# A change to a kernel

A Trainium2 kernel in Tile. Each change is traced through the code before it is run; then its result is given, and at the end why.

## The inputs

The reference program's inputs, by name, type and shape:

~~~text
L0_attn_x: float32 [16, 512, 128]
L0_attn_Wq: float32 [128, 128]
L0_attn_Wk: float32 [128, 32]
L0_attn_Wv: float32 [128, 32]
L0_attn_Wo: float32 [128, 128]
L0_ffn_Win: float32 [128, 64]
L0_ffn_bin_: float32 [64]
L0_ffn_W1: float32 [64, 16]
L0_ffn_b1: float32 [64, 16]
L0_ffn_W2: float32 [64, 16]
L0_ffn_b2: float32 [64]
L0_ffn_Wout: float32 [64, 128]
L0_ffn_bout: float32 [128]
L1_attn_W_toP: float32 [128, 64]
L1_attn_W_U: float32 [128, 64, 4]
L1_attn_W_F: float32 [128, 64]
L1_attn_W_V: float32 [64, 4]
L1_attn_W_lam: float32 [64, 64]
L1_attn_B_mat: float32 [64, 64]
L1_attn_C_mat: float32 [64, 64]
L1_attn_W_fromP: float32 [64, 128]
L1_ffn_gate_w: float32 [8, 128]
L1_ffn_w1: float32 [8, 128, 512]
L1_ffn_w2: float32 [8, 512, 128]
~~~

## The kernel

This version passes the check below.

~~~python
from contextlib import ExitStack
import concourse.bass as bass
import concourse.tile as tile
from concourse import mybir
from concourse.masks import make_causal_mask, make_identity
from concourse._compat import with_exitstack
F32 = mybir.dt.float32
U32 = mybir.dt.uint32
BF16 = mybir.dt.bfloat16
AF = mybir.ActivationFunctionType
ALU = mybir.AluOpType
AX = mybir.AxisListType
P = 128
S = 512
NT = S // P
D = 128
M = 64
HALF = 8
HD = 8
NR = 4
NG = 4
NH = NR * NG
NQP = 10
MXR = 96
E = 8
F = 512
NF = F // P
CAP = 128
EPS = 1e-5
NEG = -1.0e30
@with_exitstack
def tile_macaron(
    ctx: ExitStack,
    tc: tile.TileContext,
    x_in, wq_in, wk_in, wv_in, wo_in,
    win_in, bin_in, kw1_in, kb1_in, kw2_in, kb2_in, wout_in, bout_in,
    wtop_in, wu_in, wf_in, wvv_in, wlam_in, bmat_in, cmat_in, wfrom_in,
    gate_in, mw1_in, mw2_in,
    rope_in, rows_in,
    out,
):
    nc = tc.nc
    B = x_in.shape[0]
    PSUM = bass.MemoryType.PSUM
    const = ctx.enter_context(tc.tile_pool(name="const", bufs=1))
    x = []
    for b in range(B):
        xt = const.tile([P, NT, D], F32, name=f"x{b}")
        nc.sync.dma_start(out=xt, in_=x_in[b].rearrange("(c p) d -> p c d", p=P))
        x.append(xt)
    xnd = [tc.dram_tile([S, D], F32, name=f"xnd{b}") for b in range(B)]
    ident = const.tile([P, P], F32, name="ident")
    make_identity(nc, ident)
    mhalf = const.tile([P, NT], F32, name="mhalf")
    nc.gpsimd.memset(mhalf, -0.5)
    gate_sb = const.tile([E, D], F32, name="gate_sb")
    nc.scalar.dma_start(out=gate_sb, in_=gate_in)
    gateT = const.tile([D, E], F32, name="gateT")
    scores = const.tile([P, NT, B, E], F32, name="scores")
    probs = const.tile([P, NT, B * E], F32, name="probs")
    tokT = const.tile([CAP, B * E], F32, name="tokT")
    tokI = const.tile([CAP, B * E], U32, name="tokI")
    gainT = const.tile([CAP, B * E], F32, name="gainT")
    def layernorm(small, xt, dst):
        st = small.tile([P, NT, 6], F32, name="ln_st")
        mv = small.tile([P, NT, 2], F32, name="ln_mv")
        for c in range(NT):
            nc.vector.bn_stats(out=st[:, c, :], in_=xt[:, c, :])
        for c in range(NT):
            nc.vector.bn_aggr(out=mv[:, c, :], in_=st[:, c, :])
        ve = small.tile([P, NT], F32, name="ln_ve")
        nc.vector.tensor_scalar_add(ve, mv[:, :, 1], EPS)
        rstd = small.tile([P, NT], F32, name="ln_rstd")
        nc.gpsimd.tensor_tensor(rstd, ve, mhalf, ALU.pow)
        for c in range(NT):
            nc.vector.tensor_scalar(
                dst[:, c, :], xt[:, c, :], mv[:, c, 0:1], rstd[:, c : c + 1],
                ALU.subtract, ALU.mult,
            )
    def transposed(psum, tag, src, dst, copy):
        ps = psum.tile([P, NT, P], F32, name="ps_t", tag=tag)
        for c in range(NT):
            nc.tensor.transpose(ps[:, c, :], src[:, c, :], ident)
        copy(dst, ps.rearrange("p c q -> p (c q)"))
    def gate_scores(psum, tag, xnT, b):
        ps = psum.tile([P, NT, E], F32, name="ps_g", tag=tag)
        for c in range(NT):
            nc.tensor.matmul(ps[:, c, :], lhsT=xnT[:, bass.ts(c, P)], rhs=gateT, start=True, stop=True)
        nc.vector.tensor_copy(scores[:, :, b, :], ps)
    with ExitStack() as ph:
        cst = ph.enter_context(tc.tile_pool(name="p1_const", bufs=1))
        small = ph.enter_context(tc.tile_pool(name="p1_small", bufs=4))
        w2p = ph.enter_context(tc.tile_pool(name="p1_w2", bufs=2))
        w1p = ph.enter_context(tc.tile_pool(name="p1_w1", bufs=1))
        vap = ph.enter_context(tc.tile_pool(name="p1_va", bufs=3))
        hp = ph.enter_context(tc.tile_pool(name="p1_h", bufs=4))
        ptp = ph.enter_context(tc.tile_pool(name="p1_pt", bufs=2))
        mm = ph.enter_context(tc.tile_pool(name="p1_mm", bufs=2, space=PSUM))
        avp = ph.enter_context(tc.tile_pool(name="p1_av", bufs=1, space=PSUM))
        kap = ph.enter_context(tc.tile_pool(name="p1_ka", bufs=1, space=PSUM))
        scp = ph.enter_context(tc.tile_pool(name="p1_sc", bufs=2, space=PSUM))
        stp = ph.enter_context(tc.tile_pool(name="p1_st", bufs=2, space=PSUM))
        win = cst.tile([D, 2, M], F32, name="win")
        binc = cst.tile([P, 1], F32, name="binc")
        kw1 = cst.tile([P, HALF], F32, name="kw1")
        kb1 = cst.tile([P, HALF], F32, name="kb1")
        kw2 = cst.tile([P, HALF], F32, name="kw2")
        for a in range(2):
            rows = slice(a * M, (a + 1) * M)
            cols = slice(a * HALF, (a + 1) * HALF)
            nc.scalar.dma_start(out=win[:, a, :], in_=win_in)
            nc.scalar.dma_start(out=binc[rows, :], in_=bin_in.unsqueeze(1))
            nc.scalar.dma_start(out=kw1[rows, :], in_=kw1_in[:, cols])
            nc.scalar.dma_start(out=kb1[rows, :], in_=kb1_in[:, cols])
            nc.scalar.dma_start(out=kw2[rows, :], in_=kw2_in[:, cols])
        kb2 = cst.tile([M, 1], F32, name="kb2")
        nc.scalar.dma_start(out=kb2, in_=kb2_in.unsqueeze(1))
        wout = cst.tile([P, D], F32, name="wout")
        for a in range(2):
            nc.scalar.dma_start(out=wout[a * M : (a + 1) * M, :], in_=wout_in)
        bout = cst.tile([1, D], F32, name="bout")
        nc.scalar.dma_start(out=bout, in_=bout_in.unsqueeze(0))
        rbias = cst.tile([P, HALF], F32, name="rbias")
        nc.vector.scalar_tensor_tensor(rbias, in0=kw1, scalar=binc, in1=kb1, op0=ALU.mult, op1=ALU.add)
        w2w = cst.tile([P, HALF, D], F32, name="w2w")
        for u in range(HALF):
            nc.vector.tensor_scalar(w2w[:, u, :], wout, kw2[:, u : u + 1], 0.5, ALU.mult, ALU.mult)
        ones = cst.tile([1, P], F32, name="ones1")
        nc.gpsimd.memset(ones, 1.0)
        kcr = cst.tile([1, D], F32, name="kcr")
        kcst = cst.tile([P, NT, D], F32, name="kcst")
        KR = NR * HD
        wq = cst.tile([D, NH, HD], F32, name="wq")
        nc.scalar.dma_start(out=wq, in_=wq_in.rearrange("k (h d) -> k h d", d=HD))
        wk = cst.tile([D, 2, NR, HD], F32, name="wk")
        nc.scalar.dma_start(out=wk[:, 0, :, :], in_=wk_in.rearrange("k (h d) -> k h d", d=HD))
        wv = cst.tile([D, KR], F32, name="wv")
        nc.scalar.dma_start(out=wv, in_=wv_in)
        wo = cst.tile([D, D], F32, name="wo")
        nc.scalar.dma_start(out=wo, in_=wo_in)
        rope = cst.tile([P, 2, S], F32, name="rope")
        nc.scalar.dma_start(out=rope, in_=rope_in)
        hh = HD // 2
        wqr = cst.tile([D, NH, HD], F32, name="wqr")
        nc.vector.tensor_copy(wqr[:, :, 0:hh], wq[:, :, hh:HD])
        nc.vector.tensor_copy(wqr[:, :, hh:HD], wq[:, :, 0:hh])
        nc.vector.tensor_copy(wk[:, 1, :, 0:hh], wk[:, 0, :, hh:HD])
        nc.vector.tensor_copy(wk[:, 1, :, hh:HD], wk[:, 0, :, 0:hh])
        identb = cst.tile([P, P], BF16, name="identb")
        make_identity(nc, identb)
        causal = cst.tile([P, P], BF16, name="causal")
        make_causal_mask(nc, causal, NEG)
        QP, KP = [], []
        for i in range(NQP):
            t = cst.tile([P, NG, S], BF16, name=f"qp{i}")
            nc.gpsimd.memset(t[MXR - 32 : MXR, :, :], 0.0)
            QP.append(t)
        for i in range(3):
            t = cst.tile([P, NR, S], BF16, name=f"kp{i}")
            nc.vector.memset(t[MXR - 32 : MXR, :, :], 0.0)
            nc.vector.memset(t[MXR : MXR + 3, :, :], 1.0)
            KP.append(t)
        ROWS = slice(0, MXR + 3)
        def packed(b):
            return [QP[(NR * b + r) % NQP] for r in range(NR)], KP[b % 3]
        psg = mm.tile([D, E], F32, name="ps_gate", tag="mm")
        nc.tensor.transpose(psg, gate_sb, ident[0:E, 0:E])
        nc.vector.tensor_copy(gateT, psg)
        psc = mm.tile([1, D], F32, name="ps_kc", tag="mm")
        nc.tensor.matmul(psc, lhsT=kb2, rhs=wout[0:M, :], start=True, stop=True)
        nc.vector.tensor_add(kcr, psc, bout)
        psc = mm.tile([P, D], F32, name="ps_kc2", tag="mm")
        nc.tensor.matmul(psc, lhsT=ones, rhs=kcr, start=True, stop=True)
        for c in range(NT):
            nc.vector.tensor_scalar_mul(kcst[:, c, :], psc, 0.5)
        def norm(xt):
            st = small.tile([P, NT, 6], F32, name="ln_st")
            mv = small.tile([P, NT, 2], F32, name="ln_mv")
            for c in range(NT):
                nc.vector.bn_stats(out=st[:, c, :], in_=xt[:, c, :])
            yield
            for c in range(NT):
                nc.vector.bn_aggr(out=mv[:, c, :], in_=st[:, c, :])
            rstd = small.tile([P, NT], F32, name="ln_rstd")
            nc.vector.tensor_scalar_add(rstd, mv[:, :, 1], EPS)
            nc.gpsimd.tensor_tensor(rstd, rstd, mhalf, ALU.pow)
            yield
            yield
            xl = w2p.tile([P, NT, D], F32, name="kan_x")
            for c in range(NT):
                nc.vector.tensor_scalar(xl[:, c, :], xt[:, c, :], mv[:, c, 0:1], rstd[:, c : c + 1],
                                        ALU.subtract, ALU.mult)
            yield
            yield
            xT = yield from turned(xl, "kan_xT", w2p)
            return xl, xT
        def turned(src, name, pool):
            ps = mm.tile([P, NT, P], F32, name="ps_t", tag="mm")
            for c in range(NT):
                nc.tensor.transpose(ps[:, c, :], src[:, c, :], ident)
            yield
            dst = pool.tile([P, S], F32, name=name)
            nc.scalar.copy(dst, ps.rearrange("p c q -> p (c q)"))
            yield
            return dst
        def kan(b):
            _, xT = yield from norm(x[b])
            nc.gpsimd.tensor_tensor(x[b], x[b], kcst, ALU.add)
            ps = mm.tile([P, S], F32, name="ps_s", tag="mm")
            nc.tensor.matmul(ps, lhsT=win.rearrange("d a m -> d (a m)"), rhs=xT, start=True, stop=True)
            yield
            sk = w2p.tile([P, S], F32, name="kan_s")
            nc.scalar.copy(sk, ps)
            yield
            po = kap.tile([P, NT, D], F32, name="ps_ko")
            for u in range(HALF):
                h = hp.tile([P, S], F32, name="kan_h")
                nc.scalar.activation(h, sk, AF.Relu, bias=rbias[:, u : u + 1], scale=kw1[:, u : u + 1])
                yield
                for c in range(NT):
                    nc.tensor.matmul(po[:, c, :], lhsT=h[:, bass.ts(c, P)], rhs=w2w[:, u, :],
                                     start=(u == 0 and c == 0), stop=(u == HALF - 1), skip_group_check=True)
                yield
            nc.vector.tensor_add(x[b], po, x[b])
            yield
        def parts(src, r, dst, copies):
            copies(dst[:, 0, :], src)
            yield
            nc.gpsimd.tensor_tensor(r, src, dst[:, 0, :], ALU.subtract)
            yield
            copies(dst[:, 1, :], r)
            yield
            nc.gpsimd.tensor_tensor(dst[:, 2, :], r, dst[:, 1, :], ALU.subtract)
            yield
        def pack(to, scr, rows, first):
            for i in range(3):
                for j in range(3):
                    w = scr[i if first else j][rows]
                    k = (i * 3 + j) * HD
                    nc.sync.dma_start(out=to[k : k + HD, :, :], in_=w.rearrange("(h d) t -> d h t", d=HD))
        def attn_in(b, st):
            _, xT = yield from norm(x[b])
            pk = mm.tile([2 * KR, S], F32, name="ps_pk", tag="mm")
            nc.tensor.matmul(pk, lhsT=wk.rearrange("k w h d -> k (w h d)"), rhs=xT, start=True, stop=True)
            yield
            ka = w1p.tile([KR, S], F32, name="rope_ka")
            nc.vector.tensor_mul(ka, pk[0:KR, :], rope[0:KR, 0, :])
            kb = w1p.tile([KR, S], F32, name="rope_kb")
            nc.vector.tensor_mul(kb, pk[KR : 2 * KR, :], rope[KR : 2 * KR, 1, :])
            pa = mm.tile([P, S], F32, name="ps_pa", tag="mm")
            nc.tensor.matmul(pa, lhsT=wq.rearrange("k h d -> k (h d)"), rhs=xT, start=True, stop=True)
            yield
            k = w1p.tile([KR, S], F32, name="k")
            nc.gpsimd.tensor_tensor(k, ka, kb, ALU.add)
            ta = w1p.tile([P, S], F32, name="rope_a")
            nc.vector.tensor_mul(ta, pa, rope[:, 0, :])
            pb = mm.tile([P, S], F32, name="ps_pb", tag="mm")
            nc.tensor.matmul(pb, lhsT=wqr.rearrange("k h d -> k (h d)"), rhs=xT, start=True, stop=True)
            yield
            tb = w1p.tile([P, S], F32, name="rope_b")
            nc.vector.tensor_mul(tb, pb, rope[:, 1, :])
            pv = mm.tile([P, NT, KR], F32, name="ps_v", tag="mm")
            for c in range(NT):
                nc.tensor.matmul(pv[:, c, :], lhsT=xT[:, bass.ts(c, P)], rhs=wv, start=True, stop=True)
            yield
            q = w1p.tile([P, S], F32, name="q")
            nc.gpsimd.tensor_tensor(q, ta, tb, ALU.add)
            kpart = w1p.tile([KR, 3, S], BF16, name="kpart")
            kp_steps = parts(k, ka, kpart, nc.gpsimd.tensor_copy)
            step(kp_steps)
            va = vap.tile([P, NT, NR, 32], F32, name="va")
            nc.gpsimd.memset(va[:, :, :, HD:32], 0.0)
            nc.gpsimd.memset(va[:, :, :, HD : HD + 1], 1.0)
            nc.vector.tensor_copy(va[:, :, :, 0:HD], pv.rearrange("p c (r d) -> p c r d", d=HD))
            st["va"] = va
            yield
            qpart = w1p.tile([P, 3, S], BF16, name="qpart")
            qp_steps = parts(q, ta, qpart, nc.scalar.copy)
            while step(qp_steps):
                step(kp_steps)
                yield
            run(kp_steps)
            qp, kp = packed(b)
            scr = tc.dram_tile([3, KR, S], BF16, name=f"ks{b}")
            nc.sync.dma_start(out=scr.rearrange("i p t -> p i t"), in_=kpart)
            pack(kp, scr, slice(0, KR), False)
            scr = tc.dram_tile([3, P, S], BF16, name=f"qs{b}")
            nc.sync.dma_start(out=scr.rearrange("i p t -> p i t"), in_=qpart)
            for r in range(NR):
                while taken[0] < NR * b + r - NQP + 1:
                    yield
                pack(qp[r], scr, slice(32 * r, 32 * r + 32), True)
            yield
        def stage_in(b, st):
            yield from kan(b)
            yield from attn_in(b, st)
        BANKS = [(3, (0,)), (3, (1,)), (3, (2,)), (3, (3,)), (2, (0,)), (2, (1,)), (2, (2,)), (2, (3,)),
                 (1, (0, 1)), (1, (2, 3)), (0, (0, 1, 2, 3))]
        def in_bank(ps, gs):
            return ps.rearrange("p (u w) -> p u w", w=S // len(gs))
        def maxima(b, st):
            qp, kp = packed(b)
            for half in range(2):
                mneg = w2p.tile([P, NT, NH // 2], F32, name="mneg")
                for r in (2 * half, 2 * half + 1):
                    for c, gs in BANKS:
                        n = (c + 1) * P
                        v = in_bank(scp.tile([P, S], F32, name="ps_sc"), gs)
                        nc.tensor.matmul(v[:, :, n - P : n], lhsT=identb,
                                         rhs=causal.unsqueeze(1).to_broadcast([P, len(gs), P]),
                                         start=True, stop=False, skip_group_check=True)
                        for u, g in enumerate(gs):
                            nc.tensor.matmul(v[:, u, 0:n], lhsT=qp[r][0 : 9 * HD, g, bass.ts(c, P)],
                                             rhs=kp[0 : 9 * HD, r, 0:n],
                                             start=False, stop=(u == len(gs) - 1), skip_group_check=True)
                        h = (r % 2) * NG + gs[0]
                        nc.vector.tensor_reduce(mneg[:, c, h : h + len(gs)], v[:, :, 0:n], AX.X, ALU.max, negate=True)
                        yield
                max_rows(b, half, mneg)
        def max_rows(b, half, mneg):
            H2 = NH // 2
            ms = w2p.tile([P, NT, 3, H2], BF16, name="ms")
            r = w2p.tile([P, NT, H2], F32, name="ms_r")
            nc.vector.tensor_copy(ms[:, :, 0, :], mneg)
            nc.vector.tensor_sub(r, mneg, ms[:, :, 0, :])
            nc.vector.tensor_copy(ms[:, :, 1, :], r)
            nc.vector.tensor_sub(ms[:, :, 2, :], r, ms[:, :, 1, :])
            pm = mm.tile([3 * H2, NT, P], BF16, name="ps_m", tag="mm")
            for c in range(NT):
                nc.tensor.transpose(pm[:, c, :], ms[:, c, :, :].rearrange("p i h -> p (i h)"), identb)
            mr = w2p.tile([3 * H2, S], BF16, name="mr")
            nc.vector.tensor_copy(mr, pm.rearrange("p c q -> p (c q)"))
            scr = tc.dram_tile([3, H2, S], BF16, name=f"ms{b}_{half}")
            nc.sync.dma_start(out=scr.rearrange("i h t -> (i h) t"), in_=mr)
            for k in range(2):
                nc.sync.dma_start(out=packed(b)[0][2 * half + k][MXR : MXR + 3, :, :],
                                  in_=scr[:, k * NG : (k + 1) * NG, :])
        OFF = [0, 512, 896, 1152]
        def weights(b, st):
            qp, kp = packed(b)
            st["pt"] = {}
            for r in range(NR):
                pt = ptp.tile([P, NG, 1280], F32, name="pt")
                st["pt"][r] = pt
                for c, gs in BANKS:
                    c = NT - 1 - c
                    n = S - c * P
                    v = in_bank(stp.tile([P, S], F32, name="ps_st"), gs)
                    for u, g in enumerate(gs):
                        nc.tensor.matmul(v[:, u, 0:n], lhsT=kp[ROWS, r, bass.ts(c, P)],
                                         rhs=qp[r][ROWS, g, c * P : S], start=True, stop=True)
                    o = pt[:, gs[0] : gs[0] + len(gs), OFF[c] : OFF[c] + n]
                    nc.scalar.activation(o, v[:, :, 0:n], AF.Exp, scale=HD ** -0.5)
                    dg = o[:, :, 0:P]
                    nc.gpsimd.affine_select(out=dg, in_=dg, compare_op=ALU.is_ge, fill=0.0, base=0,
                                            pattern=[[0, len(gs)], [1, P]], channel_multiplier=-1)
                    if c == NT - 1:
                        taken[0] = NR * b + r + 1
                    yield
        def outputs(b, st, r):
            pt, va, y = st["pt"].pop(r), st["va"], st["y"]
            yield
            yield
            po = avp.tile([P, S], F32, name="ps_av")
            for c in range(NT):
                n = S - c * P
                for g in range(NG):
                    nc.tensor.matmul(po[32 * g : 32 * g + 32, c * P : S], lhsT=va[:, c, r, :],
                                     rhs=pt[:, g, OFF[c] : OFF[c] + n], start=(c == 0), stop=(c == NT - 1))
                yield
            oT = w2p.tile([P, NT, P], F32, name="oT")
            nc.scalar.copy(oT.rearrange("p c q -> p (c q)"), po)
            yield
            pq = mm.tile([P, NT, NG, 32], F32, name="ps_oq", tag="mm")
            for c in range(NT):
                nc.tensor.transpose(pq[:, c, :, :].rearrange("p r w -> p (r w)"), oT[:, c, :], ident)
            yield
            rd = small.tile([P, NT, NG, 1], F32, name="rden")
            nc.vector.reciprocal(rd, pq[:, :, :, HD : HD + 1])
            nc.vector.tensor_mul(y[:, :, r, :, :], pq[:, :, :, 0:HD], rd.to_broadcast([P, NT, NG, HD]))
            yield
        def stage_out(b, st):
            yT = yield from turned(st["y"].rearrange("p c r g d -> p c (r g d)"), "yT", w1p)
            po = mm.tile([P, NT, D], F32, name="ps_o", tag="mm")
            for c in range(NT):
                nc.tensor.matmul(po[:, c, :], lhsT=yT[:, bass.ts(c, P)], rhs=wo, start=True, stop=True)
            yield
            nc.vector.tensor_add(x[b], po, x[b])
            yield
            yield from kan(b)
            xn, xT = yield from norm(x[b])
            nc.sync.dma_start(out=xnd[b].rearrange("(c p) d -> p c d", p=P), in_=xn)
            ps = mm.tile([P, NT, E], F32, name="ps_g", tag="mm")
            for c in range(NT):
                nc.tensor.matmul(ps[:, c, :], lhsT=xT[:, bass.ts(c, P)], rhs=gateT, start=True, stop=True)
            yield
            nc.vector.tensor_copy(scores[:, :, b, :], ps)
            yield
        def step(g):
            return g is not None and next(g, g) is not g
        def run(g):
            while step(g):
                pass
        ph.enter_context(tc.manual_schedule(engines={
            mybir.EngineType.PE, mybir.EngineType.Activation, mybir.EngineType.DVE, mybir.EngineType.Pool}))
        taken = [0]
        sts = [dict() for _ in range(B)]
        run(stage_in(0, sts[0]))
        run(maxima(0, sts[0]))
        run(stage_in(1, sts[1]))
        sides = []
        def turn():
            sides[:] = [g for g in sides if step(g)]
        for b in range(B):
            sts[b]["y"] = w2p.tile([P, NT, NR, NG, HD], F32, name="y")
            wts = weights(b, sts[b])
            mxs = maxima(b + 1, sts[b + 1]) if b + 1 < B else None
            if b + 2 < B:
                sides.append(stage_in(b + 2, sts[b + 2]))
                into = sides[-1]
            for i in range(NR * len(BANKS)):
                step(wts)
                step(mxs)
                if i % len(BANKS) == 0 and i:
                    sides.append(outputs(b, sts[b], i // len(BANKS) - 1))
                if i == 13 and b > 0:
                    sides.append(stage_out(b - 1, sts[b - 1]))
                turn()
            run(mxs)
            sides.append(outputs(b, sts[b], NR - 1))
            while b + 2 < B and into in sides:
                turn()
        while sides:
            turn()
        sides.append(stage_out(B - 1, sts[B - 1]))
        while sides:
            turn()
    wexp = ctx.enter_context(tc.tile_pool(name="wexp", bufs=1))
    mw1 = wexp.tile([D, E, F], F32, name="mw1")
    mw2 = wexp.tile([P, E, NF, D], F32, name="mw2")
    for e in range(E):
        nc.scalar.dma_start(out=mw1[:, e, :], in_=mw1_in[e])
        nc.sync.dma_start(out=mw2[:, e, :, :], in_=mw2_in[e].rearrange("(c p) d -> p c d", p=P))
    def experts(last):
        with ExitStack() as ph:
            cst = ph.enter_context(tc.tile_pool(name="moe_const", bufs=1))
            gp = ph.enter_context(tc.tile_pool(name="moe_g", bufs=3))
            wp = ph.enter_context(tc.tile_pool(name="moe_w", bufs=2))
            hp = ph.enter_context(tc.tile_pool(name="moe_h", bufs=3))
            mm = ph.enter_context(tc.tile_pool(name="moe_mm", bufs=2, space=PSUM))
            php = ph.enter_context(tc.tile_pool(name="moe_ph", bufs=2, space=PSUM))
            pyp = ph.enter_context(tc.tile_pool(name="moe_py", bufs=2, space=PSUM))
            pacc = ph.enter_context(tc.tile_pool(name="moe_acc", bufs=2, space=PSUM))
            iota = cst.tile([P, S], F32, name="iota")
            nc.gpsimd.iota(iota, pattern=[[1, S]], base=0, channel_multiplier=0,
                           allow_small_or_imprecise_dtypes=True)
            mx = cst.tile([P, NT * B], F32, name="mx")
            sc3 = scores.rearrange("p c b e -> p (c b) e")
            pr3 = probs.rearrange("p c (b e) -> p (c b) e", e=E)
            nc.vector.tensor_reduce(mx, sc3, AX.X, ALU.max)
            nc.vector.tensor_sub(pr3, sc3, mx.unsqueeze(2).to_broadcast([P, NT * B, E]))
            nc.scalar.activation(pr3, pr3, AF.Exp)
            sm = cst.tile([P, NT * B], F32, name="sm")
            nc.vector.tensor_reduce(sm, pr3, AX.X, ALU.add)
            rs = cst.tile([P, NT * B], F32, name="rs")
            nc.vector.reciprocal(rs, sm)
            nc.vector.tensor_mul(pr3, pr3, rs.unsqueeze(2).to_broadcast([P, NT * B, E]))
            wk = cst.tile([P, S], F32, name="wk")
            transposed(mm, "mm", probs, wk, nc.vector.tensor_copy)
            gain = cst.tile([P, CAP], F32, name="gain")
            tok = cst.tile([P, CAP], U32, name="tok")
            for i in range(CAP // 8):
                m8 = gain[:, bass.ts(i, 8)]
                nc.vector.max(out=m8, in_=wk)
                nc.vector.max_index(tok[:, bass.ts(i, 8)], m8, wk)
                nc.vector.match_replace(out=wk, in_to_replace=m8, in_values=wk, imm_value=-1.0)
            tokf = cst.tile([P, CAP], F32, name="tokf")
            nc.vector.tensor_copy(tokf, tok)
            ps = mm.tile([P, 2, P], F32, name="ps_r", tag="mm")
            nc.tensor.transpose(ps[:, 0, :], tokf, ident)
            nc.tensor.transpose(ps[:, 1, :], gain, ident)
            nc.vector.tensor_copy(tokT, ps[:, 0, :])
            nc.vector.tensor_copy(tokI, ps[:, 0, :])
            nc.vector.tensor_scalar_mul(gainT, ps[:, 1, :], 0.5)
            def fetch(b):
                xg = gp.tile([CAP, E, D], F32, name="xg")
                for e in range(E):
                    n = b * E + e
                    nc.gpsimd.indirect_dma_start(
                        out=xg[:, e, :], out_offset=None, in_=xnd[b],
                        in_offset=bass.IndirectOffsetOnAxis(ap=tokI[:, n : n + 1], axis=0),
                    )
                return xg
            def dispatch(b, xg):
                xinT = wp.tile([D, E, CAP], F32, name="xinT")
                for half in range(2):
                    copy = nc.vector.tensor_copy if half else nc.scalar.copy
                    sl = slice(half * 4, half * 4 + 4)
                    transposed(mm, "mm", xg[:, sl, :], xinT[:, sl, :].rearrange("d e j -> d (e j)"), copy)
                return xinT
            def mlp(b, xinT):
                acc = pacc.tile([P, NT, D], F32, name="acc")
                hs, ys = {}, {}
                for step in range(E + 2):
                    if step < E:
                        e = step
                        pst = php.tile([P, NF, CAP], F32, name="ps_h")
                        for f in range(NF):
                            nc.tensor.matmul(pst[:, f, :], lhsT=mw1[:, e, bass.ts(f, P)],
                                             rhs=xinT[:, e, :], start=True, stop=True)
                        h = hp.tile([P, NF, CAP], F32, name="h")
                        nc.scalar.activation(h, pst, AF.Gelu)
                        hs[e] = h
                    if 1 <= step <= E:
                        e = step - 1
                        n = b * E + e
                        sel = hp.tile([CAP, S], F32, name="sel")
                        nc.vector.tensor_scalar(sel, iota, tokT[:, n : n + 1], None, ALU.is_equal)
                        h = hs.pop(e)
                        py = pyp.tile([CAP, D], F32, name="ps_y")
                        for f in range(NF):
                            nc.tensor.matmul(py, lhsT=h[:, f, :], rhs=mw2[:, e, f, :],
                                             start=(f == 0), stop=(f == NF - 1))
                        ye = hp.tile([CAP, D], F32, name="ye")
                        nc.vector.tensor_scalar_mul(ye, py, gainT[:, n : n + 1])
                        ys[e] = ye, sel
                    if step >= 2:
                        e = step - 2
                        ye, sel = ys.pop(e)
                        for c in range(NT):
                            nc.tensor.matmul(acc[:, c, :], lhsT=sel[:, bass.ts(c, P)], rhs=ye,
                                             start=(e == 0 and c == 0), stop=(e == E - 1),
                                             skip_group_check=True)
                nc.vector.tensor_add(x[b], acc, x[b])
                if last:
                    nc.sync.dma_start(out=out[b].rearrange("(c p) d -> p c d", p=P), in_=x[b])
            xgs = [fetch(0), fetch(1)]
            ready = dispatch(0, xgs.pop(0))
            for b in range(B):
                now = ready
                if b + 2 < B:
                    xgs.append(fetch(b + 2))
                if b + 1 < B:
                    ready = dispatch(b + 1, xgs.pop(0))
                mlp(b, now)
    experts(last=False)
    with ExitStack() as ph:
        cst = ph.enter_context(tc.tile_pool(name="ssm_const", bufs=1))
        small = ph.enter_context(tc.tile_pool(name="ssm_small", bufs=4))
        wp = ph.enter_context(tc.tile_pool(name="ssm_w", bufs=3))
        mm = ph.enter_context(tc.tile_pool(name="ssm_mm", bufs=8, space=PSUM))
        wu = cst.tile([D, M, 4], F32, name="wu")
        nc.scalar.dma_start(out=wu, in_=wu_in)
        wvb = cst.tile([D, M, 4], F32, name="wvb")
        nc.sync.dma_start(out=wvb.rearrange("p m a -> p (m a)"),
                          in_=wvv_in.rearrange("m a -> (m a)").partition_broadcast(P))
        weff = cst.tile([D, M], F32, name="weff")
        nc.scalar.dma_start(out=weff, in_=wtop_in)
        wf = cst.tile([D, M], F32, name="wf")
        nc.scalar.dma_start(out=wf, in_=wf_in)
        blocks = []
        for name, src in (("wlam", wlam_in), ("bmat", bmat_in), ("cmat", cmat_in)):
            t = cst.tile([P, P], F32, name=name)
            nc.gpsimd.memset(t, 0.0)
            for a in range(2):
                nc.sync.dma_start(out=t[a * M : (a + 1) * M, a * M : (a + 1) * M], in_=src)
            blocks.append(t)
        wlam, bmat, cmat = blocks
        wfrom = cst.tile([P, D], F32, name="wfrom")
        for a in range(2):
            nc.scalar.dma_start(out=wfrom[a * M : (a + 1) * M, :], in_=wfrom_in)
        nc.vector.tensor_mul(wu, wu, wvb)
        ws = cst.tile([D, M], F32, name="ws")
        nc.vector.tensor_reduce(ws, wu, AX.X, ALU.add)
        nc.vector.tensor_add(weff, weff, ws)
        for pair in range(B // 2):
            pt = mm.tile([P, S], F32, name="ps_t2", tag="mm")
            pf = mm.tile([P, S], F32, name="ps_f", tag="mm")
            for a in range(2):
                b = 2 * pair + a
                xl = wp.tile([P, NT, D], F32, name="xl")
                layernorm(small, x[b], xl)
                xT = wp.tile([D, S], F32, name="xT")
                transposed(mm, "mm", xl, xT, nc.scalar.copy)
                rows = slice(a * M, (a + 1) * M)
                nc.tensor.matmul(pt[rows, :], lhsT=weff, rhs=xT, start=True, stop=True)
                nc.tensor.matmul(pf[rows, :], lhsT=wf, rhs=xT, start=True, stop=True)
            t = wp.tile([P, S], F32, name="t")
            nc.vector.tensor_copy(t, pt)
            fg = wp.tile([P, S], F32, name="fg")
            nc.scalar.activation(fg, pf, AF.Sigmoid)
            pl = mm.tile([P, S], F32, name="ps_l", tag="mm")
            nc.tensor.matmul(pl, lhsT=wlam, rhs=fg, start=True, stop=True)
            lam = wp.tile([P, S], F32, name="lam")
            nc.scalar.activation(lam, pl, AF.Sigmoid)
            pu = mm.tile([P, S], F32, name="ps_u", tag="mm")
            nc.tensor.matmul(pu, lhsT=bmat, rhs=t, start=True, stop=True)
            s = wp.tile([P, S], F32, name="s")
            nc.vector.tensor_tensor_scan(s, lam, pu, 0.0, ALU.mult, ALU.add)
            pc = mm.tile([P, S], F32, name="ps_c2", tag="mm")
            nc.tensor.matmul(pc, lhsT=cmat, rhs=s, start=True, stop=True)
            tt = wp.tile([P, S], F32, name="tt")
            nc.vector.tensor_add(tt, pc, t)
            for a in range(2):
                b = 2 * pair + a
                rows = slice(a * M, (a + 1) * M)
                po = mm.tile([P, NT, D], F32, name="ps_h2", tag="mm")
                for c in range(NT):
                    nc.tensor.matmul(po[:, c, :], lhsT=tt[rows, bass.ts(c, P)], rhs=wfrom[rows, :],
                                     start=True, stop=True)
                nc.vector.tensor_add(x[b], po, x[b])
                xn = wp.tile([P, NT, D], F32, name="xl")
                layernorm(small, x[b], xn)
                nc.sync.dma_start(out=xnd[b].rearrange("(c p) d -> p c d", p=P), in_=xn)
                xT = wp.tile([D, S], F32, name="xT")
                transposed(mm, "mm", xn, xT, nc.scalar.copy)
                gate_scores(mm, "mm", xT, b)
    experts(last=True)
_INS = [
    "L0_attn_x", "L0_attn_Wq", "L0_attn_Wk", "L0_attn_Wv", "L0_attn_Wo",
    "L0_ffn_Win", "L0_ffn_bin_", "L0_ffn_W1", "L0_ffn_b1", "L0_ffn_W2", "L0_ffn_b2",
    "L0_ffn_Wout", "L0_ffn_bout",
    "L1_attn_W_toP", "L1_attn_W_U", "L1_attn_W_F", "L1_attn_W_V", "L1_attn_W_lam",
    "L1_attn_B_mat", "L1_attn_C_mat", "L1_attn_W_fromP",
    "L1_ffn_gate_w", "L1_ffn_w1", "L1_ffn_w2",
]
_OUTS = [((16, 512, 128), "float32")]
def _constants():
    import numpy as np
    f = np.float32
    half = HD // 2
    inv = (f(1.0) / np.power(f(10000.0), np.arange(half, dtype=f) / f(half))).astype(f)
    fr = (np.arange(S, dtype=f)[None, :] * inv[:, None]).astype(f)
    cos, sin = np.cos(fr).astype(f), np.sin(fr).astype(f)
    d = np.arange(P) % HD
    rope = np.stack([cos[d % half], np.where((d < half)[:, None], -sin[d % half], sin[d % half])], axis=1)
    w = np.arange(P) % 32
    rows = np.stack(
        [w // 8 == g for g in range(NG)] + [w < 16, w == 16, w >= 16, w == 0], axis=1
    )
    return {"rope": np.ascontiguousarray(rope, dtype=f), "rows": np.ascontiguousarray(rows.astype(f))}
def kernel(**inputs):
    import numpy as _np
    import concourse.bacc as _bacc
    import concourse.tile as _tile
    from concourse import mybir as _mybir
    from concourse.bass_utils import run_bass_kernel_spmd as _run
    nc = _bacc.Bacc("TRN2", target_bir_lowering=False, num_devices=1)
    given = {name: _np.ascontiguousarray(inputs[name]) for name in _INS}
    given.update(_constants())
    arrays, args = {}, []
    for name, a in given.items():
        arrays[f"in_{name}_dram"] = a
        args.append(nc.dram_tensor(f"in_{name}_dram", a.shape, _mybir.dt.from_np(a.dtype), kind="ExternalInput").ap())
    for i, (shape, dtype) in enumerate(_OUTS):
        dt = _mybir.dt.from_np(_np.dtype(dtype))
        args.append(nc.dram_tensor(f"out_{i}_dram", shape, dt, kind="ExternalOutput").ap())
    with _tile.TileContext(nc) as tc:
        tile_macaron(tc, *args)
    r = _run(nc, [arrays], core_ids=[0])
    got = tuple(r.results[0][f"out_{i}_dram"] for i in range(len(_OUTS)))
    return got[0]
~~~

## The check

Each version is built for the chip and then run in the instruction-level simulator with its race detector on. The run must end, and the outputs must be finite and agree with the reference within bounds. A version can fail by a data race, a semaphore race, a deadlock, NaN or inf, wrong values, a read of memory that it has not written, or a refusal by the build. The simulator fills memory that was never written with NaN and refuses most reads of bytes that still belong to an earlier tile. Tile gives a tile its slot at its first write; tiles of one tag take their slots in the order in which the code first writes them, while other ready work may be reordered; a deadlock over slots is found when the kernel is built.

## Change 1, to the kernel above

~~~diff
--- before.py
+++ after.py
@@ -46,8 +46,10 @@
     x = []
     for b in range(B):
         xt = const.tile([P, NT, D], F32, name=f"x{b}")
-        nc.sync.dma_start(out=xt, in_=x_in[b].rearrange("(c p) d -> p c d", p=P))
         x.append(xt)
+    def load(b):
+        nc.sync.dma_start(out=x[b], in_=x_in[b].rearrange("(c p) d -> p c d", p=P))
+    load(0)
     xnd = [tc.dram_tile([S, D], F32, name=f"xnd{b}") for b in range(B)]
     ident = const.tile([P, P], F32, name="ident")
     make_identity(nc, ident)
@@ -93,7 +95,7 @@
         w2p = ph.enter_context(tc.tile_pool(name="p1_w2", bufs=2))
         w1p = ph.enter_context(tc.tile_pool(name="p1_w1", bufs=1))
         vap = ph.enter_context(tc.tile_pool(name="p1_va", bufs=3))
-        hp = ph.enter_context(tc.tile_pool(name="p1_h", bufs=4))
+        hp = ph.enter_context(tc.tile_pool(name="p1_h", bufs=5))
         ptp = ph.enter_context(tc.tile_pool(name="p1_pt", bufs=2))
         mm = ph.enter_context(tc.tile_pool(name="p1_mm", bufs=2, space=PSUM))
         avp = ph.enter_context(tc.tile_pool(name="p1_av", bufs=1, space=PSUM))
@@ -121,58 +123,47 @@
         bout = cst.tile([1, D], F32, name="bout")
         nc.scalar.dma_start(out=bout, in_=bout_in.unsqueeze(0))
         rbias = cst.tile([P, HALF], F32, name="rbias")
-        nc.vector.scalar_tensor_tensor(rbias, in0=kw1, scalar=binc, in1=kb1, op0=ALU.mult, op1=ALU.add)
         w2w = cst.tile([P, HALF, D], F32, name="w2w")
-        for u in range(HALF):
-            nc.vector.tensor_scalar(w2w[:, u, :], wout, kw2[:, u : u + 1], 0.5, ALU.mult, ALU.mult)
         ones = cst.tile([1, P], F32, name="ones1")
-        nc.gpsimd.memset(ones, 1.0)
         kcr = cst.tile([1, D], F32, name="kcr")
         kcst = cst.tile([P, NT, D], F32, name="kcst")
         KR = NR * HD
         wq = cst.tile([D, NH, HD], F32, name="wq")
-        nc.scalar.dma_start(out=wq, in_=wq_in.rearrange("k (h d) -> k h d", d=HD))
+        nc.sync.dma_start(out=wq, in_=wq_in.rearrange("k (h d) -> k h d", d=HD))
         wk = cst.tile([D, 2, NR, HD], F32, name="wk")
-        nc.scalar.dma_start(out=wk[:, 0, :, :], in_=wk_in.rearrange("k (h d) -> k h d", d=HD))
+        nc.sync.dma_start(out=wk[:, 0, :, :], in_=wk_in.rearrange("k (h d) -> k h d", d=HD))
         wv = cst.tile([D, KR], F32, name="wv")
-        nc.scalar.dma_start(out=wv, in_=wv_in)
+        nc.sync.dma_start(out=wv, in_=wv_in)
         wo = cst.tile([D, D], F32, name="wo")
-        nc.scalar.dma_start(out=wo, in_=wo_in)
+        nc.sync.dma_start(out=wo, in_=wo_in)
         rope = cst.tile([P, 2, S], F32, name="rope")
-        nc.scalar.dma_start(out=rope, in_=rope_in)
+        nc.sync.dma_start(out=rope, in_=rope_in)
+        for b in range(1, B):
+            load(b)
         hh = HD // 2
         wqr = cst.tile([D, NH, HD], F32, name="wqr")
-        nc.vector.tensor_copy(wqr[:, :, 0:hh], wq[:, :, hh:HD])
-        nc.vector.tensor_copy(wqr[:, :, hh:HD], wq[:, :, 0:hh])
-        nc.vector.tensor_copy(wk[:, 1, :, 0:hh], wk[:, 0, :, hh:HD])
-        nc.vector.tensor_copy(wk[:, 1, :, hh:HD], wk[:, 0, :, 0:hh])
         identb = cst.tile([P, P], BF16, name="identb")
-        make_identity(nc, identb)
         causal = cst.tile([P, P], BF16, name="causal")
-        make_causal_mask(nc, causal, NEG)
-        QP, KP = [], []
-        for i in range(NQP):
-            t = cst.tile([P, NG, S], BF16, name=f"qp{i}")
-            nc.gpsimd.memset(t[MXR - 32 : MXR, :, :], 0.0)
-            QP.append(t)
-        for i in range(3):
-            t = cst.tile([P, NR, S], BF16, name=f"kp{i}")
-            nc.vector.memset(t[MXR - 32 : MXR, :, :], 0.0)
-            nc.vector.memset(t[MXR : MXR + 3, :, :], 1.0)
-            KP.append(t)
+        QP = [cst.tile([P, NG, S], BF16, name=f"qp{i}") for i in range(NQP)]
+        KP = [cst.tile([P, NR, S], BF16, name=f"kp{i}") for i in range(3)]
         ROWS = slice(0, MXR + 3)
         def packed(b):
             return [QP[(NR * b + r) % NQP] for r in range(NR)], KP[b % 3]
-        psg = mm.tile([D, E], F32, name="ps_gate", tag="mm")
-        nc.tensor.transpose(psg, gate_sb, ident[0:E, 0:E])
-        nc.vector.tensor_copy(gateT, psg)
-        psc = mm.tile([1, D], F32, name="ps_kc", tag="mm")
-        nc.tensor.matmul(psc, lhsT=kb2, rhs=wout[0:M, :], start=True, stop=True)
-        nc.vector.tensor_add(kcr, psc, bout)
-        psc = mm.tile([P, D], F32, name="ps_kc2", tag="mm")
-        nc.tensor.matmul(psc, lhsT=ones, rhs=kcr, start=True, stop=True)
-        for c in range(NT):
-            nc.vector.tensor_scalar_mul(kcst[:, c, :], psc, 0.5)
+        ph.enter_context(tc.manual_schedule(engines={
+            mybir.EngineType.PE, mybir.EngineType.Activation, mybir.EngineType.DVE, mybir.EngineType.Pool}))
+        def step(g):
+            return g is not None and next(g, g) is not g
+        def run(g):
+            while step(g):
+                pass
+        held, kan_held = [0], [0]
+        def bank(shape, dtype, name):
+            while held[0] == 2:
+                yield
+            held[0] += 1
+            return mm.tile(shape, dtype, name=name, tag="mm")
+        def freed():
+            held[0] -= 1
         def norm(xt):
             st = small.tile([P, NT, 6], F32, name="ln_st")
             mv = small.tile([P, NT, 2], F32, name="ln_mv")
@@ -195,33 +186,44 @@
             xT = yield from turned(xl, "kan_xT", w2p)
             return xl, xT
         def turned(src, name, pool):
-            ps = mm.tile([P, NT, P], F32, name="ps_t", tag="mm")
+            ps = yield from bank([P, NT, P], F32, "ps_t")
             for c in range(NT):
                 nc.tensor.transpose(ps[:, c, :], src[:, c, :], ident)
             yield
             dst = pool.tile([P, S], F32, name=name)
             nc.scalar.copy(dst, ps.rearrange("p c q -> p (c q)"))
+            freed()
             yield
             return dst
         def kan(b):
             _, xT = yield from norm(x[b])
             nc.gpsimd.tensor_tensor(x[b], x[b], kcst, ALU.add)
-            ps = mm.tile([P, S], F32, name="ps_s", tag="mm")
+            ps = yield from bank([P, S], F32, "ps_s")
             nc.tensor.matmul(ps, lhsT=win.rearrange("d a m -> d (a m)"), rhs=xT, start=True, stop=True)
             yield
             sk = w2p.tile([P, S], F32, name="kan_s")
             nc.scalar.copy(sk, ps)
-            yield
+            freed()
+            yield
+            while kan_held[0]:
+                yield
+            kan_held[0] = 1
             po = kap.tile([P, NT, D], F32, name="ps_ko")
-            for u in range(HALF):
-                h = hp.tile([P, S], F32, name="kan_h")
-                nc.scalar.activation(h, sk, AF.Relu, bias=rbias[:, u : u + 1], scale=kw1[:, u : u + 1])
+            hs = []
+            for t in range(HALF + 1):
+                if t < HALF:
+                    h = hp.tile([P, S], F32, name="kan_h")
+                    nc.scalar.activation(h, sk, AF.Relu, bias=rbias[:, t : t + 1], scale=kw1[:, t : t + 1])
+                    hs.append(h)
+                if t > 0:
+                    u = t - 1
+                    for c in range(NT):
+                        nc.tensor.matmul(po[:, c, :], lhsT=hs[u][:, bass.ts(c, P)], rhs=w2w[:, u, :],
+                                         start=(u == 0 and c == 0), stop=(u == HALF - 1), skip_group_check=True)
                 yield
-                for c in range(NT):
-                    nc.tensor.matmul(po[:, c, :], lhsT=h[:, bass.ts(c, P)], rhs=w2w[:, u, :],
-                                     start=(u == 0 and c == 0), stop=(u == HALF - 1), skip_group_check=True)
                 yield
             nc.vector.tensor_add(x[b], po, x[b])
+            kan_held[0] = 0
             yield
         def parts(src, r, dst, copies):
             copies(dst[:, 0, :], src)
@@ -240,26 +242,29 @@
                     nc.sync.dma_start(out=to[k : k + HD, :, :], in_=w.rearrange("(h d) t -> d h t", d=HD))
         def attn_in(b, st):
             _, xT = yield from norm(x[b])
-            pk = mm.tile([2 * KR, S], F32, name="ps_pk", tag="mm")
+            pk = yield from bank([2 * KR, S], F32, "ps_pk")
             nc.tensor.matmul(pk, lhsT=wk.rearrange("k w h d -> k (w h d)"), rhs=xT, start=True, stop=True)
             yield
             ka = w1p.tile([KR, S], F32, name="rope_ka")
             nc.vector.tensor_mul(ka, pk[0:KR, :], rope[0:KR, 0, :])
             kb = w1p.tile([KR, S], F32, name="rope_kb")
             nc.vector.tensor_mul(kb, pk[KR : 2 * KR, :], rope[KR : 2 * KR, 1, :])
-            pa = mm.tile([P, S], F32, name="ps_pa", tag="mm")
+            freed()
+            pa = yield from bank([P, S], F32, "ps_pa")
             nc.tensor.matmul(pa, lhsT=wq.rearrange("k h d -> k (h d)"), rhs=xT, start=True, stop=True)
             yield
             k = w1p.tile([KR, S], F32, name="k")
             nc.gpsimd.tensor_tensor(k, ka, kb, ALU.add)
             ta = w1p.tile([P, S], F32, name="rope_a")
             nc.vector.tensor_mul(ta, pa, rope[:, 0, :])
-            pb = mm.tile([P, S], F32, name="ps_pb", tag="mm")
+            freed()
+            pb = yield from bank([P, S], F32, "ps_pb")
             nc.tensor.matmul(pb, lhsT=wqr.rearrange("k h d -> k (h d)"), rhs=xT, start=True, stop=True)
             yield
             tb = w1p.tile([P, S], F32, name="rope_b")
             nc.vector.tensor_mul(tb, pb, rope[:, 1, :])
-            pv = mm.tile([P, NT, KR], F32, name="ps_v", tag="mm")
+            freed()
+            pv = yield from bank([P, NT, KR], F32, "ps_v")
             for c in range(NT):
                 nc.tensor.matmul(pv[:, c, :], lhsT=xT[:, bass.ts(c, P)], rhs=wv, start=True, stop=True)
             yield
@@ -272,6 +277,7 @@
             nc.gpsimd.memset(va[:, :, :, HD:32], 0.0)
             nc.gpsimd.memset(va[:, :, :, HD : HD + 1], 1.0)
             nc.vector.tensor_copy(va[:, :, :, 0:HD], pv.rearrange("p c (r d) -> p c r d", d=HD))
+            freed()
             st["va"] = va
             yield
             qpart = w1p.tile([P, 3, S], BF16, name="qpart")
@@ -290,6 +296,42 @@
                 while taken[0] < NR * b + r - NQP + 1:
                     yield
                 pack(qp[r], scr, slice(32 * r, 32 * r + 32), True)
+            yield
+        def prepare():
+            nc.vector.scalar_tensor_tensor(rbias, in0=kw1, scalar=binc, in1=kb1, op0=ALU.mult, op1=ALU.add)
+            nc.gpsimd.memset(ones, 1.0)
+            psc = yield from bank([1, D], F32, "ps_kc")
+            nc.tensor.matmul(psc, lhsT=kb2, rhs=wout[0:M, :], start=True, stop=True)
+            nc.vector.tensor_add(kcr, psc, bout)
+            freed()
+            yield
+            psc = yield from bank([P, D], F32, "ps_kc2")
+            nc.tensor.matmul(psc, lhsT=ones, rhs=kcr, start=True, stop=True)
+            for c in range(NT):
+                nc.vector.tensor_scalar_mul(kcst[:, c, :], psc, 0.5)
+            freed()
+            for u in range(HALF):
+                nc.vector.tensor_scalar(w2w[:, u, :], wout, kw2[:, u : u + 1], 0.5, ALU.mult, ALU.mult)
+                if u == HALF // 2:
+                    yield
+            yield
+            nc.vector.tensor_copy(wqr[:, :, 0:hh], wq[:, :, hh:HD])
+            nc.vector.tensor_copy(wqr[:, :, hh:HD], wq[:, :, 0:hh])
+            nc.vector.tensor_copy(wk[:, 1, :, 0:hh], wk[:, 0, :, hh:HD])
+            nc.vector.tensor_copy(wk[:, 1, :, hh:HD], wk[:, 0, :, 0:hh])
+            make_identity(nc, identb)
+            make_causal_mask(nc, causal, NEG)
+            yield
+            for i in range(NQP):
+                nc.gpsimd.memset(QP[i][MXR - 32 : MXR, :, :], 0.0)
+                if i < 3:
+                    nc.vector.memset(KP[i][MXR - 32 : MXR, :, :], 0.0)
+                    nc.vector.memset(KP[i][MXR : MXR + 3, :, :], 1.0)
+                yield
+            psg = yield from bank([D, E], F32, "ps_gate")
+            nc.tensor.transpose(psg, gate_sb, ident[0:E, 0:E])
+            nc.vector.tensor_copy(gateT, psg)
+            freed()
             yield
         def stage_in(b, st):
             yield from kan(b)
@@ -316,7 +358,7 @@
                         h = (r % 2) * NG + gs[0]
                         nc.vector.tensor_reduce(mneg[:, c, h : h + len(gs)], v[:, :, 0:n], AX.X, ALU.max, negate=True)
                         yield
-                max_rows(b, half, mneg)
+                sides.append(max_rows(b, half, mneg))
         def max_rows(b, half, mneg):
             H2 = NH // 2
             ms = w2p.tile([P, NT, 3, H2], BF16, name="ms")
@@ -325,16 +367,21 @@
             nc.vector.tensor_sub(r, mneg, ms[:, :, 0, :])
             nc.vector.tensor_copy(ms[:, :, 1, :], r)
             nc.vector.tensor_sub(ms[:, :, 2, :], r, ms[:, :, 1, :])
-            pm = mm.tile([3 * H2, NT, P], BF16, name="ps_m", tag="mm")
+            yield
+            yield
+            pm = yield from bank([3 * H2, NT, P], BF16, "ps_m")
             for c in range(NT):
                 nc.tensor.transpose(pm[:, c, :], ms[:, c, :, :].rearrange("p i h -> p (i h)"), identb)
+            yield
             mr = w2p.tile([3 * H2, S], BF16, name="mr")
             nc.vector.tensor_copy(mr, pm.rearrange("p c q -> p (c q)"))
+            freed()
             scr = tc.dram_tile([3, H2, S], BF16, name=f"ms{b}_{half}")
             nc.sync.dma_start(out=scr.rearrange("i h t -> (i h) t"), in_=mr)
             for k in range(2):
                 nc.sync.dma_start(out=packed(b)[0][2 * half + k][MXR : MXR + 3, :, :],
                                   in_=scr[:, k * NG : (k + 1) * NG, :])
+            yield
         OFF = [0, 512, 896, 1152]
         def weights(b, st):
             qp, kp = packed(b)
@@ -371,70 +418,80 @@
             oT = w2p.tile([P, NT, P], F32, name="oT")
             nc.scalar.copy(oT.rearrange("p c q -> p (c q)"), po)
             yield
-            pq = mm.tile([P, NT, NG, 32], F32, name="ps_oq", tag="mm")
+            pq = yield from bank([P, NT, NG, 32], F32, "ps_oq")
             for c in range(NT):
                 nc.tensor.transpose(pq[:, c, :, :].rearrange("p r w -> p (r w)"), oT[:, c, :], ident)
             yield
             rd = small.tile([P, NT, NG, 1], F32, name="rden")
             nc.vector.reciprocal(rd, pq[:, :, :, HD : HD + 1])
             nc.vector.tensor_mul(y[:, :, r, :, :], pq[:, :, :, 0:HD], rd.to_broadcast([P, NT, NG, HD]))
+            freed()
             yield
         def stage_out(b, st):
             yT = yield from turned(st["y"].rearrange("p c r g d -> p c (r g d)"), "yT", w1p)
-            po = mm.tile([P, NT, D], F32, name="ps_o", tag="mm")
+            po = yield from bank([P, NT, D], F32, "ps_o")
             for c in range(NT):
                 nc.tensor.matmul(po[:, c, :], lhsT=yT[:, bass.ts(c, P)], rhs=wo, start=True, stop=True)
             yield
             nc.vector.tensor_add(x[b], po, x[b])
+            freed()
             yield
             yield from kan(b)
             xn, xT = yield from norm(x[b])
             nc.sync.dma_start(out=xnd[b].rearrange("(c p) d -> p c d", p=P), in_=xn)
-            ps = mm.tile([P, NT, E], F32, name="ps_g", tag="mm")
+            ps = yield from bank([P, NT, E], F32, "ps_g")
             for c in range(NT):
                 nc.tensor.matmul(ps[:, c, :], lhsT=xT[:, bass.ts(c, P)], rhs=gateT, start=True, stop=True)
             yield
             nc.vector.tensor_copy(scores[:, :, b, :], ps)
-            yield
-        def step(g):
-            return g is not None and next(g, g) is not g
-        def run(g):
-            while step(g):
-                pass
+            freed()
+            yield
         ph.enter_context(tc.manual_schedule(engines={
             mybir.EngineType.PE, mybir.EngineType.Activation, mybir.EngineType.DVE, mybir.EngineType.Pool}))
         taken = [0]
         sts = [dict() for _ in range(B)]
-        run(stage_in(0, sts[0]))
-        run(maxima(0, sts[0]))
-        run(stage_in(1, sts[1]))
         sides = []
+        TURNS = NR * len(BANKS)
         def turn():
             sides[:] = [g for g in sides if step(g)]
-        for b in range(B):
-            sts[b]["y"] = w2p.tile([P, NT, NR, NG, HD], F32, name="y")
-            wts = weights(b, sts[b])
+        def finish(*gs):
+            while any(g in sides for g in gs):
+                turn()
+        first = stage_in(0, sts[0])
+        step(first)
+        sides.append(prepare())
+        sides.append(first)
+        for _ in range(18):
+            turn()
+        second = stage_in(1, sts[1])
+        sides.append(second)
+        finish(first)
+        into = second
+        for b in range(-1, B):
+            wts = weights(b, sts[b]) if b >= 0 else None
             mxs = maxima(b + 1, sts[b + 1]) if b + 1 < B else None
-            if b + 2 < B:
-                sides.append(stage_in(b + 2, sts[b + 2]))
-                into = sides[-1]
-            for i in range(NR * len(BANKS)):
+            if b >= 0:
+                sts[b]["y"] = w2p.tile([P, NT, NR, NG, HD], F32, name="y")
+            for i in range(TURNS):
                 step(wts)
                 step(mxs)
-                if i % len(BANKS) == 0 and i:
+                if b >= 0 and i and i % len(BANKS) == 0:
                     sides.append(outputs(b, sts[b], i // len(BANKS) - 1))
-                if i == 13 and b > 0:
+                if b > 0 and i == 13:
                     sides.append(stage_out(b - 1, sts[b - 1]))
+                if b + 3 < B and i == TURNS - 12:
+                    ahead = stage_in(b + 3, sts[b + 3])
+                    sides.append(ahead)
                 turn()
-            run(mxs)
-            sides.append(outputs(b, sts[b], NR - 1))
-            while b + 2 < B and into in sides:
-                turn()
-        while sides:
-            turn()
+            step(mxs)
+            if b >= 0:
+                sides.append(outputs(b, sts[b], NR - 1))
+            if b + 2 < B:
+                finish(into)
+                into = ahead
+        finish(*sides)
         sides.append(stage_out(B - 1, sts[B - 1]))
-        while sides:
-            turn()
+        finish(*sides)
     wexp = ctx.enter_context(tc.tile_pool(name="wexp", bufs=1))
     mw1 = wexp.tile([D, E, F], F32, name="mw1")
     mw2 = wexp.tile([P, E, NF, D], F32, name="mw2")
~~~

### Trace

1. Hunks in order.
- x loads go behind `load(b)`: `load(0)` first, the others after `rope`. Touches `x` tiles and the sync queue.
- `p1_h` goes from 4 to 5 slots (tag `kan_h`).
- Weight prep, masks and QP/KP memsets leave the setup; five loads move to sync; `manual_schedule` is entered earlier; `bank`/`freed`, `held` and `kan_held` are new.
- `turned`, `kan`, `attn_in`, `outputs`, `stage_out` and `max_rows` take `mm` slots through `bank`. `kan` is skewed by one trip and guards `ps_ko`.
- `prepare()` holds the removed setup work.
- `max_rows` becomes a generator appended to `sides`.
- The driver starts at b=-1; `stage_in(b+3)` begins at i=32; `finish` drains. The old `manual_schedule` line stays.

2. SBUF space, in bytes per partition with small tiles rounded to 32.
- const: 32768 + 512+32+512+32+2048+2048+1536 = 39488.
- p1_const: 15424 without QP/KP, + 40960 + 12288 = 68672.
- small 4×224 = 896.
- w2 2×11712 = 23424.
- w1 20480. va 6144. h 5×2048 = 10240. pt 40960.
- Sum 210304. The Trainium skill's SBUF page gives about 208 KiB usable, 212992. The added slot fits, with about 2,500 left. PSUM pools are unchanged: 2+1+1+2+2 = 8 banks.

3. Who writes each moved constant before its first read? `step(first)` does only `bn_stats` on `x[0]`, loaded by `load(0)`. `prepare` stands ahead of `first` in `sides`.
- Turn 1 writes `rbias`, `ones`, `kcr`; turn 2 `kcst` and `w2w` 0..4; turn 3 `w2w` 5..7; turn 4 `wqr`, `wk[:,1]`, `identb`, `causal`; turns 5..14 QP and KP; turn 15 `gateT`.
- `first` reaches `tensor_tensor(x[b], x[b], kcst, ALU.add)` at turn 7, the first `w2w` matmul after turn 10, `wk` past turn 30 and `pack` past turn 40.
- The memset of rows 64..95 overlaps packed rows 64..71, but precedes every pack. Closed by the `sides.append(prepare())` line standing before `sides.append(first)`.

4. Can two `mm` tiles be overtaken by a third? `bank` yields while `held[0] == 2`; each first write follows its return with no yield between, and `freed()` follows the last reader in each body. In `attn_in`, `kb` reads `pk` before `freed()`, then `pa` is asked for. In `prepare`, `psc` is read by all four `kcst` writes before `freed()`. So a third tile's writer always comes after the last reader of the slot it reuses. No cycle here.

5. Is `ps_ko` (one slot) safe with two kans? `while kan_held[0]: yield` precedes the tile; `kan_held[0] = 0` follows the DVE add. Trip 0 writes h0 only; trip 1 writes h1 and multiplies h0 with start at u=0,c=0; trip 8 only multiplies h7 with stop. At most two `kan_h` are live, in five slots. Start clears the bank's bits once, as the PSUM page asks.

6. `kan_s` has two slots and is held through the wait for `kan_held`; do three kans meet? Count steps without bank delay. `stage_out(b-1)` starts at i=13: its kan writes `kan_x` at 20, transposes at 22, writes `sk` at 25, and runs its inner loop from 26 to 43, with the add in the next turn. `stage_in(b+3)` starts at 32: `kan_x` at 35, transposes 37, `sk` at 40, then waits about three turns. `stage_in(b+2)`, started at i=32 of the previous iteration, held off likewise, ends its kan near i=18 and is in `attn_in` after that. Two `sk` live at once, not three.

7. `kan_x` and `kan_xT` likewise. `attn_in(b+2)` writes `kan_x` near 22, its transposes at 24, and reads xT until `pv` near 29. `stage_out` is done with its xT at 24. The next `kan_xT` is near 38. Bank delays of one to three turns leave room. `stage_out`'s final norm falls at i=1..8 of the next iteration, while `stage_in(b+3)` is inside its relu loop. The `w1p` single slots see one `attn_in` at a time, since kans are serialized and `finish(into)` ends the older stage.

8. Does `max_rows` finish before `weights` reads rows 96..98? Maxima has 44 yields; half 0 is appended on step 23, half 1 on the extra `step(mxs)` after the loop. `finish(into)` may return at once, so half 1 may start in the next iteration. It needs about five turns plus bank waits; `weights` touches `qp[2]` only at step 22. Half 0 was issued around i=22 of the previous iteration, before `weights` r=0. `maxima` is stepped outside `turn`, so the append is not lost when `sides[:]` is rebuilt. The lines order it with room.

9. QP ring: packing (b+2, r) needs `taken >= 4b+r-1`; index 4b+r-2 is the previous tenant of that slot. At iteration b's end `taken` is 4b+4, so `finish(into)` cannot spin. For b=-1, `second` needs at most -2 and passes; `stage_in(2)` r=3 needs 2, met at step 22 of iteration 0. KP slot (b+2)%3 was last read by `weights(b-1)`, all issued earlier.

10. `y`: `outputs(b,3)` takes about nine turns and is appended before the next iteration; `stage_out(b)` first reads at i=13, four turns later. Bank users near turn 7 are few: `stage_out(b-1)`'s tail only, as `stage_in(b+3)` is in its relu loop. `pt`: slot reuse at step 11 follows reads at turns 2..5. `va`: three slots; `outputs(b-1,3)` ends near turn 8 and `va(b+2)` is written near 30.

11. Tail: for b=13 `ahead` stays `stage_in(15)`, already the finished one, harmless. b=14 and 15 skip it; `mxs` is None at 15 and `step(None)` is False. `finish(*sides)` drains `outputs(15,3)` before `stage_out(15)`.

12. Nested `tc.manual_schedule`: entered twice with the same engine set. Its body is not printed, so nothing decides against it; likewise for `make_identity` and `make_causal_mask` inside it. The moved ops keep their engines and operands; Pool touches no PSUM.

13. Weighing: no certain fault. The riskiest new access is the write of `qp` rows 96..98 by the deferred `max_rows`, closed by the r=2 `weights` starting 22 steps later. The remaining doubt lies in the nested schedule context and in slot pressure under bank delays. The forecast is a pass.

Verdict before the run: it passes the check (chance of passing: 77 in 100).

### Result

The version passed the check.

## Why change 1 passed

A near version deadlocked:

~~~text
DeadlockException: Deadlock detected!
Tile ps_m_2025 (needed by I-2026, InstMatmult from kernel.py::353) is waiting for a slot of tag 'mm' of pool 'p1_mm' (bufs=2); all of that tag's slots are held by ps_pa_2020, ps_s_2023.
If the tiles on a line above must be live at the same time, raise bufs= for their tag or give some of them another tag.
  line 690, in kernel: with _tile.TileContext(nc) as tc:
~~~

From that version to this one (the hunks that bear on the fault; 9 others are left out):

~~~diff
--- before.py
+++ after.py
@@ -157,4 +157,12 @@
             while step(g):
                 pass
+        held, kan_held = [0], [0]
+        def bank(shape, dtype, name):
+            while held[0] == 2:
+                yield
+            held[0] += 1
+            return mm.tile(shape, dtype, name=name, tag="mm")
+        def freed():
+            held[0] -= 1
         def norm(xt):
             st = small.tile([P, NT, 6], F32, name="ln_st")
@@ -190,10 +199,14 @@
             _, xT = yield from norm(x[b])
             nc.gpsimd.tensor_tensor(x[b], x[b], kcst, ALU.add)
-            ps = mm.tile([P, S], F32, name="ps_s", tag="mm")
+            ps = yield from bank([P, S], F32, "ps_s")
             nc.tensor.matmul(ps, lhsT=win.rearrange("d a m -> d (a m)"), rhs=xT, start=True, stop=True)
             yield
             sk = w2p.tile([P, S], F32, name="kan_s")
             nc.scalar.copy(sk, ps)
-            yield
+            freed()
+            yield
+            while kan_held[0]:
+                yield
+            kan_held[0] = 1
             po = kap.tile([P, NT, D], F32, name="ps_ko")
             hs = []
@@ -236,5 +250,6 @@
             kb = w1p.tile([KR, S], F32, name="rope_kb")
             nc.vector.tensor_mul(kb, pk[KR : 2 * KR, :], rope[KR : 2 * KR, 1, :])
-            pa = mm.tile([P, S], F32, name="ps_pa", tag="mm")
+            freed()
+            pa = yield from bank([P, S], F32, "ps_pa")
             nc.tensor.matmul(pa, lhsT=wq.rearrange("k h d -> k (h d)"), rhs=xT, start=True, stop=True)
             yield
@@ -243,10 +258,12 @@
             ta = w1p.tile([P, S], F32, name="rope_a")
             nc.vector.tensor_mul(ta, pa, rope[:, 0, :])
-            pb = mm.tile([P, S], F32, name="ps_pb", tag="mm")
+            freed()
+            pb = yield from bank([P, S], F32, "ps_pb")
             nc.tensor.matmul(pb, lhsT=wqr.rearrange("k h d -> k (h d)"), rhs=xT, start=True, stop=True)
             yield
             tb = w1p.tile([P, S], F32, name="rope_b")
             nc.vector.tensor_mul(tb, pb, rope[:, 1, :])
-            pv = mm.tile([P, NT, KR], F32, name="ps_v", tag="mm")
+            freed()
+            pv = yield from bank([P, NT, KR], F32, "ps_v")
             for c in range(NT):
                 nc.tensor.matmul(pv[:, c, :], lhsT=xT[:, bass.ts(c, P)], rhs=wv, start=True, stop=True)
@@ -349,5 +370,5 @@
             yield
             yield
-            pm = mm.tile([3 * H2, NT, P], BF16, name="ps_m", tag="mm")
+            pm = yield from bank([3 * H2, NT, P], BF16, "ps_m")
             for c in range(NT):
                 nc.tensor.transpose(pm[:, c, :], ms[:, c, :, :].rearrange("p i h -> p (i h)"), identb)
@@ -355,4 +376,5 @@
             mr = w2p.tile([3 * H2, S], BF16, name="mr")
             nc.vector.tensor_copy(mr, pm.rearrange("p c q -> p (c q)"))
+            freed()
             scr = tc.dram_tile([3, H2, S], BF16, name=f"ms{b}_{half}")
             nc.sync.dma_start(out=scr.rearrange("i h t -> (i h) t"), in_=mr)
~~~

The riskiest place is the two-slot `mm` tag. The new driver steps several generators in turn. `max_rows` is now one of them, and several of them hold an `mm` tile across a `yield`.

The near version's message says `ps_m_2025` waits while `ps_pa_2020` and `ps_s_2023` hold both slots. Its code called `mm.tile` directly. `pa` and `ps` are written by a matmul, then a `yield` comes before `nc.vector.tensor_mul(ta, pa, rope[:, 0, :])` and `nc.scalar.copy(sk, ps)`. The transposes into `pm` were emitted in that gap, ahead of the reads that would release a slot. The engines are under `manual_schedule`; likely the emitted order therefore could not be rearranged. The full cycle is not printed.

The line that prevents this is `while held[0] == 2:` in `bank`. A third user yields, emitting nothing for that tile, until `freed()`, which stands after the last reader in each body. Since emission order follows the generators, a slot's last reader is always emitted before its next writer. The two slots are in the code and the message; that first writes keep code order is stated under the check.

In the earlier kernel `mm.tile` was also unguarded. There `max_rows` ran inline without a `yield`, and only the spacing of the generators kept a third tile away. `kan_held` guards the single `ps_ko` slot similarly; no printed run fails there.

On a chip. No chip run of this version is shown, and a pass in the simulator leaves that open.

The trace in hindsight. The forecast was right, and step 4 decided it with the cause the near run shows.

Step 8 is false in "`weights` touches `qp[2]` only at step 22": r=0 and r=1 take steps 1 to 22, so `qp[2]` is first read at step 23, i=22. The order still holds.

Step 10 is false in "four turns later": `outputs(b,3)`, without bank waits, writes `y` last at i=8, five turns before i=13.

Step 12 rested on the unprinted body of the nested `manual_schedule`, and on `make_identity` and `make_causal_mask` inside it. The pass settles that the build accepts them, and that bank delays cause no slot deadlock in this version.

To carry over. When generators that share a pool tag are interleaved under a manual schedule, check that each tile's last reader is emitted before the write of the tile that reuses its slot, across every `yield` between a write and its read.
